# A change to a kernel

A Trainium2 kernel in Tile. Each change is traced through the code before it is run; then its result is given, and at the end why.

## The inputs

From the reference program:

~~~python
kernel_name = 'mk_gnn_ffn_d2_gnn_r32_a70c26'
~~~

The reference program's inputs, by name, type and shape:

~~~text
x: float32 [3125, 256]
src: int32 [50000]
dst: int32 [50000]
L0_gnn_W1_l: float32 [256, 256]
L0_gnn_b1: float32 [256]
L0_gnn_W1_r: float32 [256, 256]
L0_gnn_W2_l: float32 [256, 256]
L0_gnn_b2: float32 [256]
L0_gnn_W2_r: float32 [256, 256]
L0_gnn_W3: float32 [256, 256]
L0_gnn_b3: float32 [256]
L0_ffn_gate_w: float32 [256, 16]
L0_ffn_gate_b: float32 [16]
L0_ffn_w1: float32 [16, 256, 512]
L0_ffn_w2: float32 [16, 256, 512]
L0_ffn_w3: float32 [16, 512, 256]
L1_gnn_W_static: float32 [3, 64, 64]
L1_gnn_b_static: float32 [3, 64]
L1_gnn_W1: float32 [256, 128]
L1_gnn_b1: float32 [128]
L1_gnn_W2: float32 [128, 64]
L1_gnn_b2: float32 [64]
L1_gnn_W_aggr: float32 [256, 256]
L1_gnn_b_aggr: float32 [256]
L1_ffn_Wg: float32 [256, 8]
L1_ffn_bg: float32 [8]
L1_ffn_W1: float32 [8, 256, 512]
L1_ffn_b1: float32 [8, 512]
L1_ffn_W2: float32 [8, 512, 256]
L1_ffn_b2: float32 [8, 256]
~~~

## The kernel

This version passes the check below. Parts that the changes do not touch are left out, as marked.

~~~python
from contextlib import ExitStack
import concourse.bass as bass
import concourse.tile as tile
from concourse import mybir
from concourse.masks import make_identity
from concourse._compat import with_exitstack
F32 = mybir.dt.float32
F32R = mybir.dt.float32r
BF16 = mybir.dt.bfloat16
F16 = mybir.dt.float16
F8 = mybir.dt.float8e4
I32 = mybir.dt.int32
AF = mybir.ActivationFunctionType
OP = mybir.AluOpType
AX = mybir.AxisListType
P = 128
N = 3125
D = 256
KD = D // P
E = 50000
NT = (N + P - 1) // P
NP = NT * P
LAST = N - (NT - 1) * P
PW = 512
TPP = PW // P
PANELS = [(c, min(PW, NP - c)) for c in range(0, NP, PW)]
EP = 125
NCH = E // EP
G = 4
KG = 2
CD = 64
EW = E // EP
ER = 16
NR16 = (E - P) // ER + 1
WN = 4
NW = NP // WN
WT = (NW + P - 1) // P
GW = 8
NG = (N + WN * GW - 1) // (WN * GW)
NF = NT * WN
EPS = 1e-5
NE0 = 16
NE1 = 8
@with_exitstack
def kernel_body(ctx: ExitStack, tc: tile.TileContext, a, out: bass.AP):
    nc = tc.nc
    consts = ctx.enter_context(tc.tile_pool(name="consts", bufs=1))
# ... lines 48 to 58 stand in the diff
    nc.vector.tensor_copy(ident16, ident)
    identr = consts.tile([P, P], F32, name="identr")
    nc.vector.tensor_copy(identr.bitcast(F32R), ident)
    fold = consts.tile([P, CD], F32, name="fold")
    nc.vector.tensor_add(fold, ident[:, :CD], ident[:, CD:])
    eps = consts.tile([P, 1], F32, name="eps")
    nc.vector.memset(eps, EPS)
    iota = consts.tile([P, P], F32, name="iota")
    nc.gpsimd.iota(iota, pattern=[[1, P]], base=0, channel_multiplier=0, allow_small_or_imprecise_dtypes=True)
    def row_of(pool, name, n):
        t = pool.tile([P, n], F32, name=f"row_{name}")
        ap = a[name]
        nc.scalar.dma_start(t, bass.AP(tensor=ap.tensor, offset=ap.offset, ap=[[0, P], [1, n]]))
        return t
    def weight(pool, name, n):
        t = pool.tile([P, KD, n], F32, name=f"w_{name}")
        nc.scalar.dma_start(t, a[name].rearrange("(k p) n -> p k n", p=P))
        return t
    deg = keep.tile([P, NT], F32, name="deg")
    rdeg = keep.tile([P, NT], F32, name="rdeg")
    dinv = keep.tile([P, NT], F32, name="dinv")
    scores0 = keep.tile([P, NT, NE0], F32, name="scores0")
# ... lines 81 to 226 stand in the diff
                        )
                    o = (w0 + 4 * b) * WN
                    nc.scalar.activation(
                        at8[:, :, o : o + 4 * WN].rearrange("p k (w r) -> p w k r", r=WN),
# ... lines 231 to 237 stand in the diff
            gw = c.enter_context(tc.tile_pool(name="gw", bufs=3))
            si = gk.tile([EP, NCH], I32, name="si")
            di = gk.tile([EP, NCH], I32, name="di")
            nc.sync.dma_start(si, a["src"].rearrange("(p c) -> p c", p=EP))
            nc.scalar.dma_start(di, a["dst"].rearrange("(p c) -> p c", p=EP))
            zw = NP // 5
            zero = gk.tile([P, zw], F32, name="zero")
            nc.vector.memset(zero, 0.0)
            for t in range(NT):
                (nc.sync, nc.scalar)[t % 2].dma_start(
                    at[t * P : (t + 1) * P, :].rearrange("p (a z) -> p a z", z=zw),
                    zero[:, None, :].to_broadcast([P, NP // zw, zw]),
                )
            nc.sync.dma_start(at[NP : NP + 1, :].rearrange("o (a z) -> (o a) z", z=zw), zero[: NP // zw])
            hi = gk.tile([EP, NCH], F32, name="hi")
            lo = gk.tile([EP, NCH], F32, name="lo")
            key = gk.tile([EP, NCH], F32, name="key")
            nc.vector.tensor_copy(hi, si)
            nc.vector.tensor_copy(lo, di)
            nc.vector.scalar_tensor_tensor(key, hi, float(NP), lo, op0=OP.mult, op1=OP.add)
            nc.vector.tensor_single_scalar(si, di, 7, op=OP.arith_shift_right)
            nc.vector.tensor_single_scalar(di, di, P - 1, op=OP.bitwise_and)
            nc.vector.tensor_copy(hi, si)
            nc.vector.tensor_copy(lo, di)
            col = gk.tile([P, P], F32, name="col")
            nc.gpsimd.iota(col, pattern=[[1, P]], base=0, channel_multiplier=-1, allow_small_or_imprecise_dtypes=True)
            before = gk.tile([P, P], F32, name="before")
# ... lines 265 to 268 left out
            pdeg = ps_one("pdeg", [P, NT])
            for g in range(NCH // G):
# ... lines 271 to 289 left out
                count = gw.tile([EP, G], F32, name="count", bufs=4)
# ... lines 291 to 298 left out
                for q in range(G):
                    nc.gpsimd.indirect_dma_start(
                        out=at_flat,
                        out_offset=bass.IndirectOffsetOnAxis(ap=place[:, q : q + 1], axis=0),
                        in_=count[:, q : q + 1],
                        in_offset=None,
# ... lines 305 to 324 left out
    def normalize(dst, x, n):
        mv = work.tile([P, TPP, 2], F32, name="mv")
        st = work.tile([P, TPP, 6], F32, name="st")
        for i in range(n):
            nc.vector.bn_stats(st[:, i, :], x[:, i, :])
            nc.vector.bn_aggr(mv[:, i, :], st[:, i, :])
        rstd = work.tile([P, TPP], F32, name="rstd")
        nc.scalar.activation(rstd[:, :n], mv[:, :n, 1], AF.Sqrt, bias=eps)
        nc.vector.reciprocal(rstd[:, :n], rstd[:, :n])
        for i in range(n):
            nc.vector.tensor_scalar(
                dst[:, i, :], x[:, i, :], mv[:, i, 0:1], rstd[:, i : i + 1], op0=OP.subtract, op1=OP.mult
            )
    def transpose_tile(dst, src):
        pt = ps_one("pt", [P, KD, P])
        for k in range(KD):
            nc.tensor.transpose(pt[:, k, :], src[:, k * P : (k + 1) * P], ident)
        nc.scalar.copy(dst, pt)
    def tiles_of(c0, w):
        return range(c0 // P, (c0 + w) // P)
    def rows_in(ap, c0, w):
        return ap[c0 : c0 + w, :].rearrange("(t p) d -> p t d", p=P)
    def product(ps, lhs, rhs, start=True, stop=True):
        for k in range(KD):
            nc.tensor.matmul(ps, lhs[:, k, :], rhs[:, k, :], start=(start and k == 0), stop=(stop and k == KD - 1))
    def load_x(pool, c0, w):
        x = pool.tile([P, TPP, D], F32, name="xp")
        n, m = w // P, min(N - c0, w) // P
        if m < n:
            nc.vector.memset(x[:, m, :], 0.0)
            nc.sync.dma_start(x[:LAST, m, :], a["x"][(NT - 1) * P :, :])
        if m:
            nc.sync.dma_start(x[:, :m, :], rows_in(a["x"], c0, m * P))
        return x
    def split(hi, lo, rows):
        nc.gpsimd.tensor_copy(hi.bitcast(F32R), rows)
        nc.gpsimd.tensor_sub(lo.bitcast(F32R), rows, hi)
# ... lines 362 to 368 left out
    def panel_of(exact, loads, c0, w, three=False):
# ... lines 370 to 381 left out
    def panel_across(exact, loads, c0, w):
        for j0 in range(0, NT, 2):
            js = range(j0, min(j0 + 2, NT))
            pb = ps_wide("pb")
            if exact:
                row = loads.tile([P, TPP, 2 * P], F32, tag="load", name="row", bufs=2)
# ... lines 388 to 403 left out
            src, dst = pb[:, : len(js), :w], bt[:, : len(js), :w]
# ... lines 405 to 410 left out
    def top2(s, n, small):
        def first_max(v, i):
# ... lines 413 to 415 left out
            nc.vector.tensor_tensor(hit, v, m[:, :, None].to_broadcast([P, NT, n]), OP.is_equal)
            nc.vector.scalar_tensor_tensor(
                hit, hit, -float(P), iota[:, None, :n].to_broadcast([P, NT, n]), op0=OP.mult, op1=OP.add
            )
            at_ = small.tile([P, NT], F32, name=f"at{i}")
            nc.vector.tensor_reduce(at_, hit, AX.X, OP.min)
            nc.vector.tensor_scalar(at_, at_, float(P), None, op0=OP.add)
            oh = small.tile([P, NT, n], F32, name=f"oh{i}")
            nc.vector.tensor_tensor(
                oh,
                iota[:, None, :n].to_broadcast([P, NT, n]),
                at_[:, :, None].to_broadcast([P, NT, n]),
                OP.is_equal,
            )
            return m, oh
        m1, oh1 = first_max(s, 1)
        rest = small.tile([P, NT, n], F32, name="rest")
        nc.vector.scalar_tensor_tensor(rest, oh1, -3e38, s, op0=OP.mult, op1=OP.add)
        m2, oh2 = first_max(rest, 2)
        return m1, oh1, m2, oh2
    def scores(s, xT, t, w, bias, n):
        pg = ps_one("pg", [P, n])
        product(pg, xT, w)
        nc.vector.tensor_add(s[:, t, :], pg, bias)
    class First:
        def __init__(self, c):
            self.pool = lambda name, bufs: c.enter_context(tc.tile_pool(name=name, bufs=bufs))
# ... lines 443 to 478 stand in the diff
            mine = f.n.tile([P, TPP, D], F32, name="mine")
            nc.sync.dma_start(mine[:, : w // P, :], rows_in(mine_of, c0, w))
            pa = ps_wide("pa")
            for k, blk in panel_of(exact, loads, c0, w):
                for m in range(KD):
                    for i in range(2):
                        nc.tensor.matmul(
# ... lines 486 to 491 stand in the diff
            for t in tiles_of(c0, w):
                o = t * P - c0
                pl = ps_one("pl", [P, D])
                product(pl, agg[:, :, o : o + P], wl)
                h = f.h.tile([P, D], F32, name="h")
                nc.vector.tensor_add(h, mine[:, o // P, :], bl)
                nc.vector.scalar_tensor_tensor(h, pl, rdeg[:, t : t + 1], h, op0=OP.mult, op1=OP.add)
                nc.scalar.activation(h, h, AF.Relu)
# ... lines 500 to 574 stand in the diff
    ones = consts.tile([P, P], F32, name="ones")
    nc.vector.memset(ones, 1.0)
    pcol = consts.tile([P, 1], F32, name="pcol")
    nc.gpsimd.iota(pcol, pattern=[[1, 1]], base=0, channel_multiplier=1, allow_small_or_imprecise_dtypes=True)
    valid = consts.tile([P, 1], F32, name="valid")
    nc.vector.tensor_scalar(valid, pcol, float(LAST), None, op0=OP.is_lt)
    node1 = consts.tile([P, NT], F32, name="node1")
    nc.gpsimd.iota(node1, pattern=[[P, NT]], base=1, channel_multiplier=1, allow_small_or_imprecise_dtypes=True)
    spare = consts.tile([P, 1], F32, name="spare")
    nc.vector.tensor_scalar(spare, pcol, float(N + 1), None, op0=OP.add)
    def blocks_of(n_exp):
        return (2 * N + n_exp * (P - 1)) // P
    def route(small, ohs, gates, n_exp):
        nb = blocks_of(n_exp)
        both = small.tile([P, NT, n_exp], F32, name="both")
        for oh in ohs:
            nc.vector.tensor_scalar(oh[:, NT - 1, :], oh[:, NT - 1, :], valid, None, op0=OP.mult)
        nc.vector.tensor_add(both, ohs[0], ohs[1])
        w = NT * n_exp
        flat = both.rearrange("p t e -> p (t e)")
        pt = ps_one("prefix", [P, w])
        nc.tensor.matmul(pt, tri, flat, start=True, stop=True)
        rank = small.tile([P, NT, n_exp], F32, name="rank")
        nc.vector.tensor_copy(rank.rearrange("p t e -> p (t e)"), pt)
        pc = ps_one("totals", [P, w])
        nc.tensor.matmul(pc, ones, flat, start=True, stop=True)
# ... lines 601 to 625 left out
        first = small.tile([P, n_exp], F32, name="first")
        nc.vector.tensor_sub(first, ends, nblk)
        nc.vector.tensor_scalar(first, first, float(P), None, op0=OP.mult)
# ... lines 629 to 641 left out
        mine = keep.tile([n_exp, nb], F32, name=f"mine{n_exp}")
        nc.vector.tensor_scalar(mine, exp, pcol[:n_exp], None, op0=OP.is_equal)
        pi = ps_one("rows", [P, 2, nb])
        for c, oh in enumerate(ohs):
            at_ = small.tile([P, NT, n_exp], F32, name="at_", bufs=2)
# ... lines 647 to 659 left out
            for t in range(NT):
                row = small.tile([P, P], F32, name="row", bufs=3)
# ... lines 662 to 685 left out
    def resident(pool, name, w):
        n_exp, rows, n = w.shape
# ... lines 688 to 691 left out
    def experts(hids, wts, xnd, xb, n_exp, idx, gate, expi, w_in, b_in, w_out, act, b_out=None, stay=()):
# ... lines 693 to 701 left out
        def begin(b):
# ... lines 703 to 715 left out
            nc.gpsimd.indirect_dma_start(
                out=xg, out_offset=None, in_=xnd[:, :],
                in_offset=bass.IndirectOffsetOnAxis(ap=idx[:, b : b + 1], axis=0),
# ... lines 719 to 727 left out
        def hidden(b, weights, bi, xg):
            xT = hids.tile([P, KD, P], F32, name="xT")
# ... lines 730 to 741 left out
        def finish(b, hid, weights):
# ... lines 743 to 745 left out
            hT = hids.tile([P, n_hid, P], F32, name="hTs")
# ... lines 747 to 749 left out
            po = ps_one("pe", [P, D])
# ... lines 751 to 754 left out
            if b_out is not None:
                mine, bo = b_out
# ... lines 757 to 763 left out
        nb = blocks_of(n_exp)
        register(0)
        ahead = [begin(0), begin(1)]
# ... lines 767 to 778 left out
    with ExitStack() as c:
        small = c.enter_context(tc.tile_pool(name="small0", bufs=1))
        s = scores0
        red = small.tile([P, NT], F32, name="red")
        nc.vector.tensor_reduce(red, s, AX.X, OP.max)
        nc.vector.tensor_sub(s, s, red[:, :, None].to_broadcast([P, NT, NE0]))
        nc.scalar.activation(s, s, AF.Exp)
        nc.vector.tensor_reduce(red, s, AX.X, OP.add)
        nc.vector.reciprocal(red, red)
        nc.vector.tensor_mul(s, s, red[:, :, None].to_broadcast([P, NT, NE0]))
        m1, oh1, m2, oh2 = top2(s, NE0, small)
        nc.vector.tensor_add(red, m1, m2)
        nc.vector.reciprocal(red, red)
        nc.vector.tensor_mul(m1, m1, red)
        nc.vector.tensor_mul(m2, m2, red)
        idx, gate, expi, _ = route(small, [oh1, oh2], [m1, m2], NE0)
    with ExitStack() as c:
        hids = c.enter_context(tc.tile_pool(name="hids0", bufs=2))
        wts = c.enter_context(tc.tile_pool(name="wts0", bufs=3))
        def silu_gate(hid, ph, bi):
            nc.scalar.activation(hid, ph[:, 0, :], AF.Silu)
            nc.vector.tensor_mul(hid, hid, ph[:, 1, :])
        experts(
            hids, wts, xnd0, xb0, NE0, idx, gate, expi,
            [a["L0_ffn_w1"], a["L0_ffn_w2"]], None, a["L0_ffn_w3"], silu_gate, stay=[w1_all],
        )
    ffn0.close()
# ... lines 806 to 821 stand in the diff
            split(g0[:, t0 : t0 + n, 0, :], g0[:, t0 : t0 + n, 1, :], g[:, :n, :])
        def second_graph(exact):
            one = F32 if exact else F32R
            with ExitStack() as c:
                loads = c.enter_context(tc.tile_pool(name="loads1", bufs=3))
                cw = c.enter_context(tc.tile_pool(name="cw1", bufs=1))
                gw = c.enter_context(tc.tile_pool(name="gw1", bufs=2))
                ws = cw.tile([P, 3, CD], F32, name="ws")
                for i in range(2):
                    nc.scalar.dma_start(
                        ws[i * CD : (i + 1) * CD], a["L1_gnn_W_static"].rearrange("i p q -> p i q")
                    )
                bs = row_of(cw, "L1_gnn_b_static", 3 * CD)
                bs2 = cw.tile([CD, 1], F32, name="bs2")
                nc.scalar.dma_start(bs2, a["L1_gnn_b_static"][2:3, :].rearrange("i (p o) -> p (i o)", o=1))
                wd1 = weight(cw, "L1_gnn_W1", P)
                bd1 = cw.tile([P, 1], F32, name="bd1")
                nc.scalar.dma_start(bd1, a["L1_gnn_b1"].rearrange("(p o) -> p o", o=1))
                wd2 = cw.tile([P, CD], F32, name="wd2")
                nc.scalar.dma_start(wd2, a["L1_gnn_W2"])
                bd2 = cw.tile([CD, 1], F32, name="bd2")
                nc.scalar.dma_start(bd2, a["L1_gnn_b2"].rearrange("(p o) -> p o", o=1))
                wa = weight(cw, "L1_gnn_W_aggr", D)
                ba = row_of(cw, "L1_gnn_b_aggr", D)
                gw1 = weight(cw, "L1_ffn_Wg", NE1)
                gb1 = row_of(cw, "L1_ffn_bg", NE1)
                def dynamic(c0, w):
                    pe = ps_one("pe1", [P, PW])
                    for k in range(KD):
                        nc.tensor.matmul(
                            pe[:, :w], wd1[:, k, :], xT[:, k, c0 : c0 + w], start=(k == 0), stop=(k == KD - 1)
                        )
                    e1 = gw.tile([P, PW], F32, tag="wide", name="e1")
                    nc.scalar.activation(e1[:, :w], pe[:, :w], AF.Gelu, bias=bd1)
                    pw = ps_one("pew", [CD, PW])
                    nc.tensor.matmul(pw[:, :w], wd2, e1[:, :w], start=True, stop=True)
                    ew = gw.tile([CD, PW], F32, name="ew")
                    nc.vector.tensor_scalar(ew[:, :w], pw[:, :w], bd2, None, op0=OP.add)
                    pd = ps_one("pd", [P, PW])
                    for j, bt in panel_across(exact, loads, c0, w):
                        nc.tensor.matmul(
                            pd[:, :w], xc[:, j].rearrange("p i q -> p (i q)").bitcast(one), bt,
                            start=(j == 0), stop=(j == NT - 1),
                        )
                    both = gw.tile([P, PW], F32, tag="wide", name="both")
                    nc.scalar.copy(both[:, :w], pd[:, :w])
                    pf = ps_one("pf", [CD, PW])
                    nc.tensor.matmul(pf[:, :w], fold, both[:, :w], start=True, stop=True)
                    nc.vector.tensor_mul(xT[:CD, 0, c0 : c0 + w], ew[:, :w], pf[:, :w])
                def finish(c0, w):
                    n, t0 = w // P, c0 // P
                    x = xp.tile([P, TPP, D], F32, name="x")
                    nc.sync.dma_start(x[:, :n, :], rows_in(xb0, c0, w))
                    for i in range(n):
                        po = ps_one("po", [P, D])
                        product(po, xT[:, :, c0 + i * P : c0 + (i + 1) * P], wa)
# ... lines 878 to 884 stand in the diff
                        nT = gw.tile([P, KD, P], F32, name="nT")
                        transpose_tile(nT, rows[:, i, :])
                        scores(scores1, nT, t0 + i, gw1, gb1, NE1)
                g = g0
                for i in range(3):
                    nxt = g1 if i == 0 else g0
                    for c0, w in PANELS:
                        n, t0 = w // P, c0 // P
                        pc = ps_wide("pc")[:, 0, :]
                        for k, blk in panel_of(exact, loads, c0, w, True):
                            nc.tensor.matmul(
                                pc[:, :w], g[:, k].rearrange("p i q -> p (i q)").bitcast(one), blk,
                                start=(k == 0), stop=False,
                            )
                        for t in tiles_of(c0, w):
                            o = t * P - c0
                            nc.tensor.matmul(
                                pc[:, o : o + P], g[:, t].rearrange("p i q -> p (i q)").bitcast(one), identr.bitcast(one),
                                start=False, stop=(o + P == w),
                            )
                        gT = gw.tile([P, PW], F32, tag="wide", name="gT")
                        nc.scalar.copy(gT[:, :w], pc[:, :w])
                        if i < 2:
                            pw = ps_one("pw", [P, TPP, CD])
                            for o in range(n):
                                nc.tensor.matmul(
                                    pw[:, o, :], gT[:, o * P : (o + 1) * P], ws[:, i, :], start=True, stop=True
# ... lines 912 to 923 left out
                        else:
                            pw = ps_one("pwT", [CD, PW])
# ... lines 926 to 933 left out
                            v = gw.tile([CD, PW], F32, tag="wide", name="vT")
# ... lines 935 to 950 left out
    with ExitStack() as c:
        small = c.enter_context(tc.tile_pool(name="small1", bufs=1))
        _, oh1, _, oh2 = top2(scores1, NE1, small)
        idx, gate, expi, mine = route(small, [oh1, oh2], None, NE1)
    with ExitStack() as c:
        hids = c.enter_context(tc.tile_pool(name="hids1", bufs=2))
# ... lines 957 to 992 left out
~~~

## The check

Each version is built for the chip and then run in the instruction-level simulator with its race detector on. The run must end, and the outputs must be finite and agree with the reference within bounds. A version can fail by a data race, a semaphore race, a deadlock, NaN or inf, wrong values, a read of memory that it has not written, or a refusal by the build. The simulator fills memory that was never written with NaN and refuses most reads of bytes that still belong to an earlier tile. Tile gives a tile its slot at its first write; tiles of one tag take their slots in the order in which the code first writes them, while other ready work may be reordered; a deadlock over slots is found when the kernel is built. The race detector takes semaphore waits and drains, with what follows from them, as order. Queue order serves between TensorE's matmuls and transposes, except in the row-tile case below; on another engine it does not order a compute instruction's write after an earlier compute instruction's read, whatever the distance. It also counts as data races, when nothing orders them, two engines on one PSUM bank and 32-partition quadrant, reads included; two matmuls from different row tiles of one tiling mode into one bank and quadrant; and two Pool instructions in which different Q7 cores both read or both write the same 16 partitions, the cores being counted from each operand's start partition. A wait on an engine's compute instruction covers its earlier compute instructions. Most reads of SBUF or PSUM bytes last written under another tensor's name are refused, padding included.

## Change 1, to the kernel above

~~~diff
--- before.py
+++ after.py
@@ -48,11 +48,18 @@
     keep = ctx.enter_context(tc.tile_pool(name="keep", bufs=1))
     work = ctx.enter_context(tc.tile_pool(name="work", bufs=2))
     dram = ctx.enter_context(tc.tile_pool(name="dram", bufs=1, space=bass.MemoryType.DRAM))
-    psum = ctx.enter_context(tc.tile_pool(name="psum", bufs=1, space=bass.MemoryType.PSUM))
+    here = {}
+    def open_psum(c, wide):
+        here["psum"] = c.enter_context(tc.tile_pool(name=f"psum{wide}", bufs=1, space=bass.MemoryType.PSUM))
+        here["wide"] = wide
+    def open_rows(c):
+        here["rows"] = c.enter_context(tc.tile_pool(name="rows", bufs=2))
     def ps_wide(name):
-        return psum.tile([P, 2, PW], F32, tag="wide", name=name, bufs=2)
+        return here["psum"].tile([P, 2, PW], F32, tag="wide", name=name, bufs=here["wide"])
     def ps_one(name, shape):
-        return psum.tile(shape, F32, tag="one", name=name, bufs=4)
+        return here["psum"].tile(shape, F32, tag="one", name=name, bufs=4)
+    def rows_tile():
+        return here["rows"].tile([P, TPP, D], F32, name="rows")
     ident = consts.tile([P, P], F32, name="ident")
     make_identity(nc, ident)
     ident16 = consts.tile([P, P], BF16, name="ident16")
@@ -81,146 +88,122 @@
     scores1 = keep.tile([P, NT, NE1], F32, name="scores1")
     NR = NP + P
     xnd0, xnd1, xb0, xb1 = (dram.tile([NR, D], F32, name=n) for n in ("xnd0", "xnd1", "xb0", "xb1"))
-    behind = work.tile([P, TPP, D], F32, name="rows")[:, 0, :]
-    nc.vector.memset(behind, 0.0)
-    for t in (xnd0, xnd1, xb0, xb1):
-        nc.scalar.dma_start(t[NP:, :], behind)
     own = [dram.tile([NP, D], F32, name=f"own{i}") for i in range(2)]
     h1d = dram.tile([NT, P, 2, D], F32, name="h1d")
     at = dram.tile([NP + 1, NP], F32, name="at")
     graph = ctx.enter_context(ExitStack())
     gpool = graph.enter_context(tc.tile_pool(name="graph", bufs=1))
     at8 = gpool.tile([P, NT, NP], F8, name="at8")
-    def build_sorted(meanwhile):
+    def build_sorted(c):
         found = keep.tile([1, 1], F32, name="found")
-        sums = keep.tile([P, 2 * NG], F32, name="sums")
-        with ExitStack() as c:
-            gl = c.enter_context(tc.tile_pool(name="sl", bufs=1))
-            begin = c.enter_context(ExitStack())
-            gk = begin.enter_context(tc.tile_pool(name="sk", bufs=1))
-            flat = at8.rearrange("p k n -> p (k n)")
-            used = [0]
-            def room(shape, dtype, size=4):
-                n = 1
-                for d in shape[1:]:
-                    n *= d
-                t = flat[: shape[0], used[0] : used[0] + n * size].bitcast(dtype)
-                used[0] += n * size
-                if len(shape) == 3:
-                    t = t.rearrange("p (a b) -> p a b", b=shape[2])
-                return t
-            di = gk.tile([EP, EW], I32, name="sdi")
-            nc.scalar.dma_start(di, a["dst"].rearrange("(p c) -> p c", c=EW))
-            def iota_of(name, shape, pattern, base=0, mult=0, dtype=F32):
-                t = (gk if dtype is F32 else gl).tile(shape, dtype, name=name)
-                nc.gpsimd.iota(t, pattern=pattern, base=base, channel_multiplier=mult, allow_small_or_imprecise_dtypes=True)
-                return t
-            start = iota_of("start", [EP, WT * P], [[WN, WT * P]])
-            start_ = iota_of("start_", [P, WT], [[WN * P, WT]], mult=WN)
-            io_key = iota_of("io_key", [P, NF, 4], [[1, NF], [0, 4]], dtype=F16)
-            io_lo = iota_of("io_lo", [P, P, 4], [[1, P], [0, 4]], dtype=F16)
-            io_rel = iota_of("io_rel", [P, WN], [[1, WN]], dtype=F16)
-            ones16 = gk.tile([P, P], F16, name="ones16")
-            nc.vector.memset(ones16, 1.0)
-            first = gk.tile([EP, 1], F32, name="first")
-            nc.vector.tensor_copy(first, di[:, :1])
-            cmp = gk.tile([EP, WT * P], F16, name="cmp")
-            nc.vector.tensor_scalar(cmp, start, first, None, op0=OP.is_gt)
-            prow = ps_one("prow", [P, WT])
-            for i in range(WT):
-                nc.tensor.matmul(prow[:, i : i + 1], cmp[:, i * P : (i + 1) * P], ones16[:EP, :1], start=True, stop=True)
-            row = gk.tile([P, WT], F32, name="row0")
-            nc.vector.tensor_scalar(row, prow, -1.0, 0.0, op0=OP.add, op1=OP.max)
-            rowi = gk.tile([P, WT], I32, name="rowi")
-            nc.vector.tensor_copy(rowi, row)
-            wide = room([P, WT, EW], I32)
-            for i in range(WT):
-                nc.gpsimd.indirect_dma_start(
-                    out=wide[:, i, :], out_offset=None, in_=a["dst"].rearrange("(p c) -> p c", c=EW),
-                    in_offset=bass.IndirectOffsetOnAxis(ap=rowi[:, i : i + 1], axis=0),
-                )
-            less = gk.tile([P, WT, EW // ER], F32, name="less")
+        sums = scores1.rearrange("p t e -> p (t e)")[:, : 2 * NG]
+        gl = c.enter_context(tc.tile_pool(name="sl", bufs=1))
+        gk = c.enter_context(tc.tile_pool(name="sk", bufs=2))
+        gw = c.enter_context(tc.tile_pool(name="sw", bufs=3))
+        def iota_of(pool, name, shape, pattern, base=0, mult=0, dtype=F32):
+            t = pool.tile(shape, dtype, name=name)
+            nc.gpsimd.iota(t, pattern=pattern, base=base, channel_multiplier=mult, allow_small_or_imprecise_dtypes=True)
+            return t
+        flat = at8.rearrange("p k n -> p (k n)")
+        di = flat[:EP, : 4 * EW].bitcast(I32)
+        start = flat[:EP, 4 * EW : 4 * EW + 4 * WT * P].bitcast(F32)
+        cmp = flat[:EP, 4 * EW + 4 * WT * P :][:, : 2 * WT * P].bitcast(F16)
+        nc.scalar.dma_start(di, a["dst"].rearrange("(p c) -> p c", c=EW))
+        nc.gpsimd.iota(
+            start, pattern=[[WN, WT * P]], base=0, channel_multiplier=0, allow_small_or_imprecise_dtypes=True
+        )
+        start_ = iota_of(gl, "start_", [P, WT], [[WN * P, WT]], mult=WN)
+        ones16 = gl.tile([P, 1], F16, name="ones16")
+        nc.vector.memset(ones16, 1.0)
+        keys, los = (gl.tile([P, WT * P], F16, name=n) for n in ("keys", "los"))
+        first = gl.tile([EP, 1], F32, name="first")
+        nc.vector.tensor_copy(first, di[:, :1])
+        nc.vector.tensor_scalar(cmp, start, first, None, op0=OP.is_gt)
+        prow = ps_one("prow", [P, WT])
+        for i in range(WT):
+            nc.tensor.matmul(prow[:, i : i + 1], cmp[:, i * P : (i + 1) * P], ones16[:EP], start=True, stop=True)
+        row = gl.tile([P, WT], F32, name="row0")
+        nc.vector.tensor_scalar(row, prow, -1.0, 0.0, op0=OP.add, op1=OP.max)
+        rowi = gl.tile([P, WT], I32, name="rowi")
+        nc.vector.tensor_copy(rowi, row)
+        io_key = iota_of(gl, "io_key", [P, NF, 4], [[1, NF], [0, 4]], dtype=F16)
+        io_lo = iota_of(gl, "io_lo", [P, P, 4], [[1, P], [0, 4]], dtype=F16)
+        io_rel = iota_of(gl, "io_rel", [P, WN], [[1, WN]], dtype=F16)
+        def fetch(out_, name, width, index):
+            nc.gpsimd.indirect_dma_start(
+                out=out_, out_offset=None, in_=a[name].rearrange("(p c) -> p c", c=width),
+                in_offset=bass.IndirectOffsetOnAxis(ap=index, axis=0),
+            )
+        def prepare():
+            for i, (c0, w) in enumerate(PANELS):
+                wide = gk.tile([P, EW], I32, name="wide", bufs=1)
+                fetch(wide, "dst", EW, rowi[:, i : i + 1])
+                less = gk.tile([P, EW // ER], F32, name="less")
+                nc.vector.tensor_scalar(
+                    less, wide.rearrange("p (s r) -> p s r", r=ER)[:, :, 0], start_[:, i : i + 1], None, op0=OP.is_lt
+                )
+                sub = gk.tile([P, 1], F32, name="sub")
+                nc.vector.tensor_reduce(sub, less, AX.X, OP.add)
+                nc.vector.scalar_tensor_tensor(
+                    sub, row[:, i : i + 1], float(EW // ER), sub, op0=OP.mult, op1=OP.add
+                )
+                nc.vector.tensor_scalar(sub, sub, -1.0, 0.0, op0=OP.add, op1=OP.max)
+                subi = gk.tile([P, 1], I32, name="subi")
+                nc.vector.tensor_scalar(subi, sub, float(NR16 - 1), None, op0=OP.min)
+                near = gk.tile([P, 2, P], I32, name="near", bufs=1)
+                for j, name in enumerate(("dst", "src")):
+                    fetch(near[:, j, :], name, ER, subi)
+                yield
+                di, si = near[:, 0, :], near[:, 1, :]
+                dig = gk.tile([P, 3, P], F32, name="dig", bufs=1)
+                rel, key, lo = (dig[:, j, :] for j in range(3))
+                nc.vector.tensor_scalar(rel, di, start_[:, i : i + 1], None, op0=OP.subtract)
+                nc.vector.scalar_tensor_tensor(key, rel, 1.0 - WN, rel, op0=OP.add, op1=OP.mult)
+                nc.vector.tensor_scalar(key, key, 0.0, 1024.0, op0=OP.is_gt, op1=OP.mult)
+                nc.vector.tensor_scalar(rel, rel, 0.0, float(WN - 1), op0=OP.max, op1=OP.min)
+                nc.vector.tensor_add(rel, rel, key)
+                nc.vector.tensor_single_scalar(di, si, 7, op=OP.arith_shift_right)
+                nc.vector.scalar_tensor_tensor(key, di, float(WN), rel, op0=OP.mult, op1=OP.add)
+                nc.vector.tensor_single_scalar(si, si, P - 1, op=OP.bitwise_and)
+                nc.vector.tensor_copy(lo, si)
+                pd = ps_one("pgot", [P, 3, P])
+                for j in range(3):
+                    nc.tensor.transpose(pd[:, j, :], dig[:, j, :], ident)
+                relT = gk.tile([P, P], F16, name="relT", bufs=1)
+                for t, j in ((relT, 0), (keys[:, i * P : (i + 1) * P], 1), (los[:, i * P : (i + 1) * P], 2)):
+                    nc.scalar.copy(t, pd[:, j, :])
+                ohr = gk.tile([P, P, WN], F16, name="ohr", bufs=1)
+                nc.vector.tensor_tensor(
+                    ohr, io_rel[:, None, :].to_broadcast([P, P, WN]), relT[:, :, None].to_broadcast([P, P, WN]),
+                    OP.is_equal,
+                )
+                n, t0 = w // P, c0 // P
+                pdeg = ps_one("sdeg", [P, TPP])
+                for t in range(n):
+                    nc.tensor.matmul(
+                        pdeg[:, t : t + 1], ohr[:, t * P // WN : (t + 1) * P // WN, :].rearrange("p w r -> p (w r)"), ones16,
+                        start=True, stop=True,
+                    )
+                nc.vector.tensor_copy(deg[:, t0 : t0 + n], pdeg[:, :n])
+                degrees(t0, n)
+                yield
+        def onehot(t, io, at_, nb):
+            v = at_.rearrange("p (b c) -> p b c", c=4)
+            n = io.shape[1]
             nc.vector.tensor_tensor(
-                less, wide.rearrange("p w (s r) -> p w s r", r=ER)[:, :, :, 0],
-                start_[:, :, None].to_broadcast([P, WT, EW // ER]), OP.is_lt,
+                t, io[:, None, :, :].to_broadcast([P, nb, n, 4]), v[:, :, None, :].to_broadcast([P, nb, n, 4]),
+                OP.is_equal,
             )
-            sub = gk.tile([P, WT], F32, name="sub")
-            nc.vector.tensor_reduce(sub, less, AX.X, OP.add)
-            nc.vector.scalar_tensor_tensor(sub, row, float(EW // ER), sub, op0=OP.mult, op1=OP.add)
-            nc.vector.tensor_scalar(sub, sub, -1.0, 0.0, op0=OP.add, op1=OP.max)
-            subi = gk.tile([P, WT], I32, name="subi")
-            nc.vector.tensor_scalar(subi, sub, float(NR16 - 1), None, op0=OP.min)
-            near = room([P, WT, 2 * P], I32)
-            for i in range(WT):
-                nc.gpsimd.indirect_dma_start(
-                    out=near[:, i, :P], out_offset=None, in_=a["dst"].rearrange("(r c) -> r c", c=ER),
-                    in_offset=bass.IndirectOffsetOnAxis(ap=subi[:, i : i + 1], axis=0),
-                )
-                nc.gpsimd.indirect_dma_start(
-                    out=near[:, i, P:], out_offset=None, in_=a["src"].rearrange("(r c) -> r c", c=ER),
-                    in_offset=bass.IndirectOffsetOnAxis(ap=subi[:, i : i + 1], axis=0),
-                )
-            di, si = near[:, :, :P], near[:, :, P:]
-            shape = [P, WT, P]
-            rel = room(shape, F32)
-            nc.vector.tensor_tensor(rel, di, start_[:, :, None].to_broadcast(shape), OP.subtract)
-            off = room(shape, F32)
-            nc.vector.scalar_tensor_tensor(off, rel, 1.0 - WN, rel, op0=OP.add, op1=OP.mult)
-            nc.vector.tensor_scalar(off, off, 0.0, 1024.0, op0=OP.is_gt, op1=OP.mult)
-            nc.vector.tensor_scalar(rel, rel, 0.0, float(WN - 1), op0=OP.max, op1=OP.min)
-            nc.vector.tensor_add(rel, rel, off)
-            hi = room(shape, I32)
-            nc.vector.tensor_single_scalar(hi, si, 7, op=OP.arith_shift_right)
-            key = off
-            nc.vector.scalar_tensor_tensor(key, hi, float(WN), rel, op0=OP.mult, op1=OP.add)
-            nc.vector.tensor_single_scalar(hi, si, P - 1, op=OP.bitwise_and)
-            lo = room(shape, F32)
-            nc.vector.tensor_copy(lo, hi)
-            got = []
-            for i, t in enumerate((rel, key, lo)):
-                pd = ps_wide("pgot").rearrange("p a b -> p (a b)")
-                for j in range(WT):
-                    nc.tensor.transpose(pd[:, j * P : (j + 1) * P], t[:, j, :], ident)
-                g = gl.tile([P, WT * P], F16, name=f"got{i}")
-                (nc.scalar.copy if i == 1 else nc.vector.tensor_copy)(g, pd[:, : WT * P])
-                got.append(g)
-            rel, key, lo = got
-            def onehot(t, io, at_, nb):
-                v = at_.rearrange("p (b c) -> p b c", c=4)
-                n = io.shape[1]
-                nc.vector.tensor_tensor(
-                    t, io[:, None, :, :].to_broadcast([P, nb, n, 4]), v[:, :, None, :].to_broadcast([P, nb, n, 4]),
-                    OP.is_equal,
-                )
-            ohr = room([P, NW, WN], F16, 2)
-            nc.vector.tensor_tensor(
-                ohr, io_rel[:, None, :].to_broadcast([P, NW, WN]), rel[:, :NW, None].to_broadcast([P, NW, WN]), OP.is_equal
-            )
-            ohr_ = ohr.rearrange("p w r -> p (w r)")
-            pdeg = ps_one("sdeg", [P, NT])
-            for t in range(NT):
-                nc.tensor.matmul(pdeg[:, t : t + 1], ohr_[:, t * P : (t + 1) * P], ones16[:, :1], start=True, stop=True)
-            nc.vector.tensor_copy(deg, pdeg)
-            ones = gk.tile([P, P], F32, name="ones32")
-            nc.vector.memset(ones, 1.0)
-            ptot = ps_one("ptot", [P, NT])
-            nc.tensor.matmul(ptot, ones, deg, start=True, stop=True)
-            total = gk.tile([1, 1], F32, name="total")
-            nc.vector.tensor_reduce(total, ptot[:1, :], AX.X, OP.add)
-            nc.vector.tensor_scalar(found, total, float(E), None, op0=OP.is_equal)
-            begin.close()
-            meanwhile()
-            gw = c.enter_context(tc.tile_pool(name="sw", bufs=3))
+        def count():
             nc.gpsimd.memset(at8[:, :, NG * GW * WN :], 0.0)
-            banks = [t[:, b, :] for t in (ps_wide("pcount"), ps_wide("pcount")) for b in range(2)]
             for g in range(NG):
                 w0 = g * GW
                 ohk = gw.tile([P, 2, NF, 4], F16, name="ohk")
-                onehot(ohk, io_key, key[:, w0 : w0 + GW], 2)
+                onehot(ohk, io_key, keys[:, w0 : w0 + GW], 2)
                 ohl = gw.tile([P, 2, P, 4], F16, name="ohl")
-                onehot(ohl, io_lo, lo[:, w0 : w0 + GW], 2)
+                onehot(ohl, io_lo, los[:, w0 : w0 + GW], 2)
                 for b in range(2):
-                    pw = banks[(2 * g + b) % 4]
+                    pw = here["psum"].tile([P, PW], F32, name="pcount", bufs=2)
                     for w in range(4):
                         nc.tensor.matmul(
                             pw[:, w * NF : (w + 1) * NF], ohl[:, b, :, w], ohk[:, b, :, w], start=True, stop=True
@@ -231,7 +214,8 @@
                         pw[:, : 4 * NF].rearrange("p (w k r) -> p w k r", w=4, r=WN),
                         AF.Copy, accum_out=sums[:, 2 * g + b : 2 * g + b + 1], saturate=True,
                     )
-        return found, sums
+                yield
+        return prepare(), count(), found, sums
     def build_graph():
         with ExitStack() as c:
             gk = c.enter_context(tc.tile_pool(name="gk", bufs=1))
@@ -443,36 +427,38 @@
             self.rows = self.pool("rows0", NT + 1)
             self.xp = self.pool("xp", 2)
             self.n = self.pool("n0", 2)
-            self.w1r = weight(self.pool("cwn", 1), "L0_gnn_W1_r", D)
-        def more(self):
-            cw = self.cw = self.pool("cw0", 1)
             self.h = self.pool("h0", 2)
-            self.w1l = weight(cw, "L0_gnn_W1_l", D)
-            self.w2l, self.w2r = weight(cw, "L0_gnn_W2_l", D), weight(cw, "L0_gnn_W2_r", D)
-            self.w3 = weight(cw, "L0_gnn_W3", D)
-            self.b1, self.b2, self.b3 = (row_of(cw, f"L0_gnn_b{i}", D) for i in (1, 2, 3))
+        def weights1(self, c):
+            cw = c.enter_context(tc.tile_pool(name="cw1", bufs=1))
+            self.w1r = weight(cw, "L0_gnn_W1_r", D)
+            self.w1l, self.w2r = weight(cw, "L0_gnn_W1_l", D), weight(cw, "L0_gnn_W2_r", D)
+            self.b1 = row_of(cw, "L0_gnn_b1", D)
+        def weights2(self, c):
+            cw = c.enter_context(tc.tile_pool(name="cw2", bufs=1))
+            self.w2l, self.w3 = weight(cw, "L0_gnn_W2_l", D), weight(cw, "L0_gnn_W3", D)
+            self.b2, self.b3 = (row_of(cw, f"L0_gnn_b{i}", D) for i in (2, 3))
             self.gw = weight(cw, "L0_ffn_gate_w", NE0)
             self.gb = row_of(cw, "L0_ffn_gate_b", NE0)
         def split_rows(self):
             return self.rows.tile([P, 2, D], F32, name="hl")
-    def norms0(f):
-        parts = []
+    def norms0(f, parts):
         for c0, w in PANELS:
-            x = load_x(f.xp, c0, w)
-            rows = work.tile([P, TPP, D], F32, name="rows")
-            normalize(rows, x, w // P)
+            rows = load_x(f.xp, c0, w)
+            normalize(rows, rows, w // P)
             mine = f.n.tile([P, TPP, D], F32, name="mine")
             for i in range(w // P):
                 hl = f.split_rows()
-                split(hl[:, 0, :], hl[:, 1, :], rows[:, i, :])
+                nc.scalar.copy(hl[:, 0, :].bitcast(F32R), rows[:, i, :])
+                nc.gpsimd.tensor_sub(hl[:, 1, :].bitcast(F32R), rows[:, i, :], hl[:, 0, :])
                 parts.append(hl)
                 xT = f.n.tile([P, KD, P], F32, name="xT")
                 transpose_tile(xT, rows[:, i, :])
                 pr = ps_one("pr", [P, D])
                 product(pr, xT, f.w1r)
                 nc.scalar.copy(mine[:, i, :], pr)
-            nc.sync.dma_start(rows_in(own[0], c0, w), mine[:, : w // P, :])
-        return parts
+                if i == w // P - 1:
+                    nc.sync.dma_start(rows_in(own[0], c0, w), mine[:, : w // P, :])
+                yield
     def sage(f, exact, loads, parts, wl, bl, mine_of, done):
         one = F32 if exact else F32R
         for c0, w in PANELS:
@@ -486,6 +472,7 @@
                             pa[:, m, :w], parts[k][:, i, m * P : (m + 1) * P].bitcast(one), blk,
                             start=(k == 0 and i == 0), stop=(k == NT - 1 and i == 1),
                         )
+                yield None
             agg = f.h.tile([P, KD, PW], F32, name="agg", bufs=1)
             nc.vector.tensor_copy(agg[:, 0, :w], pa[:, 0, :w])
             nc.scalar.copy(agg[:, 1, :w], pa[:, 1, :w])
@@ -500,75 +487,129 @@
                 hT = f.h.tile([P, KD, P], F32, name="hT")
                 transpose_tile(hT, h)
                 done(t, o // P, h, hT)
+                yield None
             yield c0, w
-    def degrees():
-        nc.vector.tensor_scalar(rdeg, deg, 1.0, None, op0=OP.max)
-        nc.vector.reciprocal(rdeg, rdeg)
-        nc.vector.tensor_scalar(dinv, deg, 1.0, 1e-12, op0=OP.add, op1=OP.max)
-        nc.scalar.activation(dinv, dinv, AF.Sqrt)
-        nc.vector.reciprocal(dinv, dinv)
-    def convolutions(f, exact, parts):
-        with ExitStack() as c:
-            loads = c.enter_context(tc.tile_pool(name="loads0", bufs=3))
-            degrees()
-            mine2 = []
-            def done1(t, i, h, hT):
-                hl = f.h.tile([P, 2, D], F32, name="hl1")
-                split(hl[:, 0, :], hl[:, 1, :], h)
-                nc.sync.dma_start(h1d[t], hl)
-                pr = ps_one("pr", [P, D])
-                product(pr, hT, f.w2r)
-                if i == 0:
-                    mine2.append(f.h.tile([P, TPP, D], F32, name="mine2", bufs=1))
-                nc.scalar.copy(mine2[-1][:, i, :], pr)
-            for c0, w in sage(f, exact, loads, parts, f.w1l, f.b1, own[0], done1):
+    def degrees(t0, n):
+        d, r, i = (t[:, t0 : t0 + n] for t in (deg, rdeg, dinv))
+        nc.vector.tensor_scalar(r, d, 1.0, None, op0=OP.max)
+        nc.vector.reciprocal(r, r)
+        nc.vector.tensor_scalar(i, d, 1.0, 1e-12, op0=OP.add, op1=OP.max)
+        nc.scalar.activation(i, i, AF.Sqrt)
+        nc.vector.reciprocal(i, i)
+    def convolution1(f, exact, loads, parts):
+        mine2 = []
+        def done1(t, i, h, hT):
+            hl = f.h.tile([P, 2, D], F32, name="hl1")
+            split(hl[:, 0, :], hl[:, 1, :], h)
+            nc.sync.dma_start(h1d[t], hl)
+            pr = ps_one("pr", [P, D])
+            product(pr, hT, f.w2r)
+            if i == 0:
+                mine2.append(f.xp.tile([P, TPP, D], F32, name="xp"))
+            nc.scalar.copy(mine2[-1][:, i, :], pr)
+        for panel in sage(f, exact, loads, parts, f.w1l, f.b1, own[0], done1):
+            if panel:
+                c0, w = panel
                 nc.sync.dma_start(rows_in(own[1], c0, w), mine2[-1][:, : w // P, :])
-            parts = []
-            for t in range(NT):
-                parts.append(f.split_rows())
-                nc.sync.dma_start(parts[t], h1d[t])
-            xs = []
-            def done2(t, i, h, hT):
-                if i == 0:
-                    xs.append(load_x(f.xp, t * P, min(PW, NP - t * P)))
-                x = xs[-1]
-                po = ps_one("po", [P, D])
-                product(po, hT, f.w3)
-                nc.vector.tensor_add(x[:, i, :], x[:, i, :], f.b3)
-                nc.vector.tensor_add(x[:, i, :], x[:, i, :], po)
-            for c0, w in sage(f, exact, loads, parts, f.w2l, f.b2, own[1], done2):
-                n = w // P
-                nc.sync.dma_start(rows_in(xb0, c0, w), xs[-1][:, :n, :])
-                rows = work.tile([P, TPP, D], F32, name="rows")
-                normalize(rows, xs[-1], n)
-                nc.sync.dma_start(rows_in(xnd0, c0, w), rows[:, :n, :])
-                for i in range(n):
-                    xT = f.n.tile([P, KD, P], F32, name="xT")
-                    transpose_tile(xT, rows[:, i, :])
-                    scores(scores0, xT, c0 // P + i, f.gw, f.gb, NE0)
+            yield panel
+    def convolution2(f, exact, loads):
+        parts = []
+        for t in range(NT):
+            parts.append(f.split_rows())
+            nc.sync.dma_start(parts[t], h1d[t])
+        xs = []
+        def done2(t, i, h, hT):
+            if i == 0:
+                xs.append(load_x(f.xp, t * P, min(PW, NP - t * P)))
+            x = xs[-1]
+            po = ps_one("po", [P, D])
+            product(po, hT, f.w3)
+            nc.vector.tensor_add(x[:, i, :], x[:, i, :], f.b3)
+            nc.vector.tensor_add(x[:, i, :], x[:, i, :], po)
+        for panel in sage(f, exact, loads, parts, f.w2l, f.b2, own[1], done2):
+            if not panel:
+                continue
+            c0, w = panel
+            n = w // P
+            nc.sync.dma_start(rows_in(xb0, c0, w), xs[-1][:, :n, :])
+            rows = rows_tile()
+            normalize(rows, xs[-1], n)
+            nc.sync.dma_start(rows_in(xnd0, c0, w), rows[:, :n, :])
+            for i in range(n):
+                xT = f.n.tile([P, KD, P], F32, name="xT")
+                transpose_tile(xT, rows[:, i, :])
+                scores(scores0, xT, c0 // P + i, f.gw, f.gb, NE0)
+    def steps(generator, n):
+        for _ in range(n):
+            if next(generator, True) is True:
+                break
     flag = keep.tile([1, 1], I32, name="flag")
     with ExitStack() as c:
         f = First(c)
-        parts = []
-        found, sums = build_sorted(lambda: parts.extend(norms0(f)))
-        top = f.n.tile([P, 1], F32, name="top")
-        nc.vector.tensor_reduce(top, sums, AX.X, OP.max)
-        ptop = ps_one("ptop", [1, P])
-        nc.tensor.transpose(ptop, top, ident)
-        top1 = f.n.tile([1, 1], F32, name="top1")
-        nc.vector.tensor_reduce(top1, ptop, AX.X, OP.max)
-        nc.vector.tensor_scalar(top1, top1, 15.0, None, op0=OP.is_le)
-        nc.vector.tensor_tensor(flag, top1, found, OP.mult)
-        f.more()
-        convolutions(f, False, parts)
+        with ExitStack() as c1:
+            open_psum(c1, 1)
+            f.weights1(c1)
+            loads = c1.enter_context(tc.tile_pool(name="loads0", bufs=3))
+            prepared, counted, found, sums = build_sorted(c1)
+            parts = []
+            norms, sage1 = norms0(f, parts), convolution1(f, False, loads, parts)
+            steps(prepared, 1)
+            steps(norms, 8)
+            steps(prepared, 2)
+            per = PW // (WN * GW)
+            for i in range(NT - 8):
+                steps(norms, 1)
+                steps(counted, 1 if i < per else 0)
+            steps(prepared, 2)
+            ahead = per
+            for i, (c0, w) in enumerate(PANELS):
+                if i:
+                    steps(prepared, 2)
+                todo = NT + w // P + 1
+                for j in range(todo):
+                    steps(sage1, 1)
+                    until = per * (i + 1) + per * (j + 1) // todo
+                    steps(counted, until - ahead)
+                    ahead = until
+            ones = f.n.tile([P, P], F32, name="xT")
+            nc.vector.memset(ones, 1.0)
+            ptot = ps_one("ptot", [P, NT])
+            nc.tensor.matmul(ptot, ones, deg, start=True, stop=True)
+            total = f.n.tile([1, 1], F32, name="total")
+            nc.vector.tensor_reduce(total, ptot[:1, :], AX.X, OP.add)
+            nc.vector.tensor_scalar(found, total, float(E), None, op0=OP.is_equal)
+            top = f.n.tile([P, 1], F32, name="top")
+            nc.vector.tensor_reduce(top, sums, AX.X, OP.max)
+            ptop = ps_one("ptop", [1, P])
+            nc.tensor.transpose(ptop, top, ident)
+            top1 = f.n.tile([1, 1], F32, name="top1")
+            nc.vector.tensor_reduce(top1, ptop, AX.X, OP.max)
+            nc.vector.tensor_scalar(top1, top1, 15.0, None, op0=OP.is_le)
+            nc.vector.tensor_tensor(flag, top1, found, OP.mult)
+        open_psum(ctx, 2)
+        with ExitStack() as c1:
+            open_rows(c1)
+            behind = rows_tile()[:, 0, :]
+            nc.vector.memset(behind, 0.0)
+            for t in (xnd0, xnd1, xb0, xb1):
+                nc.scalar.dma_start(t[NP:, :], behind)
+            f.weights2(c1)
+            convolution2(f, False, c1.enter_context(tc.tile_pool(name="loads0", bufs=3)))
     sorted_ = nc.values_load(flag, min_val=0, max_val=1)
     with tc.If(sorted_ == 0):
         build_graph()
+        degrees(0, NT)
         with ExitStack() as c:
             f = First(c)
-            parts = norms0(f)
-            f.more()
-            convolutions(f, True, parts)
+            open_rows(c)
+            f.weights1(c)
+            f.weights2(c)
+            loads = c.enter_context(tc.tile_pool(name="loads0", bufs=3))
+            parts = []
+            steps(norms0(f, parts), NT)
+            for _ in convolution1(f, True, loads, parts):
+                pass
+            convolution2(f, True, loads)
     tri = consts.tile([P, P], F32, name="tri")
     nc.gpsimd.iota(tri, pattern=[[1, P]], base=0, channel_multiplier=-1, allow_small_or_imprecise_dtypes=True)
     nc.vector.tensor_scalar(tri, tri, 0.0, None, op0=OP.is_gt)
@@ -806,16 +847,17 @@
     with ExitStack() as c:
         gp = c.enter_context(tc.tile_pool(name="gp", bufs=1))
         xp = c.enter_context(tc.tile_pool(name="xp1", bufs=2))
+        open_rows(c)
         xT = gp.tile([P, KD, NP], F32, name="xT")
         g0, g1, xc = (gp.tile([P, NT, 2, CD], F32, name=n) for n in ("g0", "g1", "xc"))
         for c0, w in PANELS:
             n, t0 = w // P, c0 // P
             x = xp.tile([P, TPP, D], F32, name="x")
             nc.sync.dma_start(x[:, :n, :], rows_in(xb0, c0, w))
-            rows = work.tile([P, TPP, D], F32, name="rows")
+            rows = rows_tile()
             normalize(rows, x, n)
             split(xc[:, t0 : t0 + n, 0, :], xc[:, t0 : t0 + n, 1, :], rows[:, :n, :CD])
-            g = work.tile([P, TPP, CD], F32, name="g")
+            g = xp.tile([P, TPP, CD], F32, name="g")
             for i in range(n):
                 transpose_tile(xT[:, :, c0 + i * P : c0 + (i + 1) * P], rows[:, i, :])
                 nc.vector.tensor_scalar(g[:, i, :], rows[:, i, :CD], dinv[:, t0 + i : t0 + i + 1], None, op0=OP.mult)
@@ -878,7 +920,7 @@
                         nc.vector.tensor_add(x[:, i, :], x[:, i, :], ba)
                         nc.vector.tensor_add(x[:, i, :], x[:, i, :], po)
                     nc.sync.dma_start(rows_in(xb1, c0, w), x[:, :n, :])
-                    rows = work.tile([P, TPP, D], F32, name="rows")
+                    rows = rows_tile()
                     normalize(rows, x, n)
                     nc.sync.dma_start(rows_in(xnd1, c0, w), rows[:, :n, :])
                     for i in range(n):
~~~

### Trace

1. Hunks in diff order.
 - Pools: PSUM is reached through `here`; `open_psum(c, wide)` gives "wide" `wide` slots, "one" 4. "rows" gets its own pool.
 - `build_sorted` becomes generators `prepare()` and `count()`; `di`, `start`, `cmp` are views of `at8`; `sums` is a view of `scores1`; "pcount" is a 2-slot PSUM tag.
 - `First`: weights split into `weights1`/`weights2`; `norms0` is a generator normalizing in place; `sage` yields `None` per step.
 - `degrees(t0, n)` is sliced; convolutions split; `mine2` moves to tag "xp".
 - The driver interleaves the generators; the If branch is rewired; the second graph uses `rows_tile()` and takes `g` from `xp`.

2. PSUM space. In phase 1, `open_psum(c1, 1)` gives one `[P, 2, PW]` F32 slot = 2 banks, "one" 4 banks, "pcount" `[P, PW]` with `bufs=2` 2 banks: 8. After `c1` exits, `open_psum(ctx, 2)` gives 4 + 4 = 8. The second pool is entered on `ctx` while SBUF pools of `c` are open and `c` exits first. Only the nesting across memory spaces differs; the printed lines do not show whether the builder minds. A small risk remains.

3. Views of `at8`. NT=25, NP=3200, so `flat` has 80000 bytes. `di` takes bytes 0–1599 (EW=400), `start` 1600–5183 (WT=7, 896 F32), `cmp` 5184–6975 (896 F16). Offsets divide by 4 and 2, which satisfies the Trainium skill's SBUF page: an operand starts at a multiple of its element size. Could `count()` overwrite `cmp` early? Its memset and activations are traced after the `prow` matmuls, so Tile makes those whose bytes overlap `cmp` wait. The name is the same tensor throughout.

4. Index math in `prepare`. PANELS has 7 entries and WT=7, so panel i is window tile i. `wide` is `[P, 400]` gathered at `rowi[:, i : i + 1]`, between 0 and 124. `subi` is capped at NR16-1 = 3117; 3117·16+128 = 50000, the exact end. Does reusing `di` for `si >> 7` destroy live data? `rel` has read `di` already; `key` reads the shifted value; then `si` is masked into `lo`. The arithmetic matches the removed block, with `key` serving as `off`. Largest key 24·4+3+1024 = 1123, exact in F16. Closed.

5. The transposes. `pd` is `[P, 3, P]` F32, 1536 bytes, one bank. Three transposes use disjoint columns, each complete by itself, so clearing the bank's bits does no harm. ScalarE reads it to F16 SBUF. `ohr` slices `t*32:(t+1)*32` give `[P, 128]`, and `ones16` is `[P, 1]`. The last panel has n=1, `deg[:, 24:25]`. All 25 columns of `deg` are covered.

6. Is each key prepared before it is counted? per = 512/32 = 16. Calls: `steps(prepared, 1)` does 0A; the next 2 do 0B, 1A; the norm loop counts groups 0–15 from panel 0's keys; 2 more do 1B, 2A. Panel i=0 counts groups 16–31 from keys 128–255, ready from 1B. At i=1, 2B precedes groups 32–47. At i=5, 6B precedes groups 96 and 97 (windows 768–783). NG=98, so `next(generator, True) is True` ends the rest. No unwritten key is read.

7. Are `at8` columns ready for `sage1`? Panel 0 starts after 16 groups (512 columns); panel i after `16*(i+1)`; panel 6 after all 98, plus the memset of columns 3136 on, done in the first `counted` step. `todo = NT + w // P + 1` equals 25 `None`, then w/128 `None`, then one tuple: 30, and 27 for panel 6. This takes one `k` per item from `panel_of`, whose body is left out; `parts[k]` and `stop=(k == NT - 1 ...)` agree. The tuple reaches `convolution1` after all rows, and its DMA to `own[1]` is issued before the yield.

8. Norm steps: 8 + 17 = 25 = NT, so all `parts` and the last `own[0]` DMA exist before `sage1` starts. In-place normalization: all `bn_stats` of a panel are traced before the `tensor_scalar` writes. For panel 6, m = 53//128 = 0, so the tile is zeroed and 53 rows are loaded. `hl[:, 0, :]` is written by ScalarE and read by GpSimd, both in SBUF; Tile adds the wait.

9. Slots. Could the single "wide" slot deadlock? `pa` is the only printed wide tile in phase 1; its last readers, the `agg` copies, are traced before the next panel's `pa`. "one" tiles never live across a yield. "near", "wide" of `sk` and "dig" with `bufs=1` are refilled only after their readers in code order. "xp" has 2 slots: `mine2` ends with its DMA to `own[1]`; `done2` loads follow. "hl" has 26 slots against 25+25 tiles; the second set waits on first-convolution readers, all traced earlier. "pcount" is read by its own activation directly after its matmuls. No cycle.

10. PSUM groups: `pa` accumulates m=0 in one bank and m=1 in the other. `count()` interleaves matmuls only into its own banks, so no `first_mm` clears `pa`'s bits. Two live tiles never share a bank, and within one tile Tile serializes two engines on the same bank, so no engine pair meets in one bank unordered.

11. `sums`: `scores1` flattened has 200 columns, the view 196 = 2·98, all written as `accum_out` before `tensor_reduce(top, ...)`. `scores()` later rewrites every `scores1` column before `top2`. `ones` under name "xT" in `f.n` is memset before the `ptot` matmul. `found` is written before `flag`.

12. SBUF in phase 1, in bytes: `at8` 80000, rows0 26·2048 = 53248, xp 8192, n0 about 10400, h0 12288, cw1 7168, sl about 5700, sk about 5900, sw 10944, constants, keep and work about 8400: near 202000. `loads0` is left out; the rest stands against about 212800 (about 208 KiB per the Trainium skill's SBUF page). The total cannot be closed, yet it leaves room. In the If branch, weights and rows shrink against the old layout (no `mine2` in h0, no `work` "g").

13. Second phase: `behind` is memset before four DMAs, outside the If. `weights2` supplies `w2l`, `w3`, `b2`, `b3`, `gw`, `gb` before use. In the If, `degrees(0, NT)` follows `build_graph()`, both weight sets are loaded, and `open_rows` precedes `convolution2`. The second graph opens rows before its first `rows_tile()`.

14. Weighing: the riskiest new access is `at8` serving as scratch and then being counted while `sage1` reads it; it closes by `until = per * (i + 1) + per * (j + 1) // todo`, which keeps counting one panel ahead, with Tile tracking overlap. What remains open is the unseen `loads0` space and pool nesting. No fault follows from the printed lines; a pass is forecast.

Verdict before the run: it passes the check (chance of passing: 76 in 100).

### Result

The version passed the check.

## Why change 1 passed

A near version read memory that it had not written, or went out of bounds:

~~~text
RuntimeError: Attempt to read data for sbuf tensor keys_144 (id: 26) accessed memory that's uninitialized
~~~

From that version to this one:

~~~diff
--- before.py
+++ after.py
@@ -557,13 +557,11 @@
             steps(norms, 8)
             steps(prepared, 2)
-            for _ in range(NT - 8):
+            per = PW // (WN * GW)
+            for i in range(NT - 8):
                 steps(norms, 1)
-                steps(counted, 1)
+                steps(counted, 1 if i < per else 0)
             steps(prepared, 2)
-            per = PW // (WN * GW)
-            ahead = NT - 8
+            ahead = per
             for i, (c0, w) in enumerate(PANELS):
-                steps(counted, per * (i + 1) - ahead)
-                ahead = max(ahead, per * (i + 1))
                 if i:
                     steps(prepared, 2)
@@ -573,5 +571,5 @@
                     until = per * (i + 1) + per * (j + 1) // todo
                     steps(counted, until - ahead)
-                    ahead = max(ahead, until)
+                    ahead = until
             ones = f.n.tile([P, P], F32, name="xT")
             nc.vector.memset(ones, 1.0)
~~~

The easiest place to break is the handover from `prepare()` to `count()`. Panel i's 128 windows of `keys` and `los` are written only after the panel's first `yield`, and `onehot(ohk, io_key, keys[:, w0 : w0 + GW], 2)` takes 8 windows per group, so 16 groups use up one panel.

Before the norm loop the driver has made three `prepared` calls: both halves of panel 0 and the first half of panel 1. Only windows 0 to 127 exist, enough for groups 0 to 15. `steps(counted, 1 if i < per else 0)` stops there. The following `steps(prepared, 2)` writes panel 1 before group 16.

The near version called `steps(counted, 1)` on all `NT - 8` = 17 trips. Its group 16 read `keys[:, 128:136]` before panel 1's copy was issued, matching the message about `keys_144`. The rule is the check's: a version can fail by a read of memory that it has not written. Tile keeps a write that is traced after an overlapping read behind that read, so it cannot pull the later write forward.

In the panel loop, `until` reaches 16·(i + 2) after panel i, while `steps(prepared, 2)` has completed panel i + 1. Groups 96 and 97 run at i = 5, after panel 6.

On a chip. No chip run of this version is shown, and a pass in the simulator leaves that open.

The trace in hindsight. The forecast was right. Step 6 decided it: it counted the prepared halves, stopped the norm loop at group 15 and put panel 1's second half before group 16, exactly the spot where the near version failed.

Step 12 is false in "weights and rows shrink against the old layout": the same five weights, three biases and gate pair are loaded, and the rows tiles stay two of 4096 bytes. Only its parenthesis names real savings.

Steps 9 and 12 rested on left-out lines: the body of `panel_of` and the blocks of `loads0`. The pass settles, for the build, that space and the pool nesting doubted in step 2 are accepted. Step 14 ranked the `at8` scratch above the `keys` handover that broke the near version.

To carry over. When producer and consumer generators are interleaved by a driver with counted steps, tabulate what each producer call has written against the highest index each consumer call reads, above all on the last trip of a warm-up loop whose count differs from the panel's group count.
